# A change to a kernel

A Trainium2 kernel in Tile for eight cores. Each change is traced through the code before it is run; then its result is given, and at the end why.

## The inputs

From the reference program:

~~~python
kernel_name = 'mk_decoder_preln_d1_seqx_r8_3f6fa4'
~~~

The reference program's inputs, by name, type and shape, before any split over the cores:

~~~text
x: bfloat16 [16, 256, 128]
ctx_1024: bfloat16 [16, 64, 128]
L0_attn_Wq: bfloat16 [128, 128]
L0_attn_Wk: bfloat16 [128, 128]
L0_attn_Wv: bfloat16 [128, 128]
L0_attn_Wo: bfloat16 [128, 128]
L0_attn_gamma: bfloat16 [128]
L0_attn_beta: bfloat16 [128]
L0_xattn_Wk: bfloat16 [128, 128]
L0_xattn_Wv: bfloat16 [128, 128]
L0_xattn_bv: bfloat16 [128]
L0_xattn_Wq: bfloat16 [128, 128]
L0_xattn_bq: bfloat16 [128]
L0_xattn_Wo: bfloat16 [128, 128]
L0_xattn_bo: bfloat16 [128]
L0_ffn_Wr: bfloat16 [128, 8]
L0_ffn_br: bfloat16 [8]
L0_ffn_W1: bfloat16 [8, 128, 512]
L0_ffn_b1: bfloat16 [8, 512]
L0_ffn_W2: bfloat16 [8, 512, 128]
L0_ffn_b2: bfloat16 [8, 128]
~~~

## The kernel

This version passes the check below.

~~~python
import math
from contextlib import nullcontext
from concourse import mybir
from concourse.libnrt import PhysicalAddress, get_dma_mask_from_physical, logical_to_physical_core_id
from concourse.masks import make_identity
BF = mybir.dt.bfloat16
I32 = mybir.dt.int32
HIGH = 1e25
F32 = mybir.dt.float32
ALU = mybir.AluOpType
ACT = mybir.ActivationFunctionType
AX = mybir.AxisListType
_C8 = ("core_a", "core_b", "hbm")
def input_shard_spec():
    return {"x": (_C8, None, None), "ctx_1024": (_C8, None, None)}
def kernel(tc, ins, outs):
    nc = tc.nc
    out = outs[0]
    from contextlib import ExitStack
    with ExitStack() as es:
        const = es.enter_context(tc.sbuf_pool(name="const", bufs=1))
        work = es.enter_context(tc.sbuf_pool(name="work", bufs=2))
        hp = es.enter_context(tc.sbuf_pool(name="hp", bufs=6))
        psb = es.enter_context(tc.psum_pool(name="psb", bufs=2))
        psa = es.enter_context(tc.psum_pool(name="psa", bufs=2))
        psm = es.enter_context(tc.psum_pool(name="psm", bufs=1))
        alt = es.enter_context(tc.sbuf_pool(name="alt", bufs=2))
        chk = const.tile([128, 2, 34, 1], F32, name="chk")
        turn = [0]
        def mmb(b):
            def alloc(shape, dt=F32):
                return psm.tile(shape, dt, name="mm%d" % b, tag="mm%d" % b, bufs=1)
            return alloc
        def mm(shape, dt=F32):
            turn[0] ^= 1
            return mmb(turn[0])(shape, dt)
        def acc(shape, dt=F32):
            return psa.tile(shape, dt, name="acc", tag="acc")
        def vcopy(o, i):
            nc.vector.tensor_copy(o, i)
        def acopy(o, i):
            nc.scalar.copy(o, i)
        zt = const.tile([128, 128], BF, name="zt")
        nc.vector.memset(zt[:], 0.0)
        ident = const.tile([128, 128], BF, name="ident")
        make_identity(nc, ident[:])
        ones = const.tile([1, 128], BF, name="ones")
        nc.vector.memset(ones[:], 1.0)
        eps = const.tile([128, 1], F32, name="eps")
        nc.vector.memset(eps[:], 1e-5)
        vxs = [const.tile([128, 2, 16, 9], BF, name="vx%d" % b) for b in range(2)]
        vx1one = vxs[1][:, 0, :, 8]
        xn3 = const.tile([128, 4, 128], BF, name="xn3")
        for b in range(2):
            nc.vector.memset(vxs[b][:, :, :, 8:9], 1.0)
        nc.vector.memset(xn3[:, :, 0:1], 1.0)
        vo = const.tile([128, 2, 129], BF, name="vo")
        nc.gpsimd.memset(vo[:], 0.0)
        for b in range(2):
            nc.gpsimd.memset(vo[64 * b : 64 * b + 64, b, 128:129], 1.0)
        halves = [const.tile([128, 8, 256], BF, name="every%d" % g) for g in range(2)]
        for t in halves:
            nc.vector.memset(t[:], 0.0)
        everys = [halves[n // 2][64 * (n % 2) : 64 * (n % 2) + 64] for n in range(4)]
        flags = const.tile([1, 8, 16], BF, name="flags")
        with tc.block(schedule_with_timeline_sim=True):
            nc.scalar.preload_act_table_set("natural_log_exp_and_others")
            x_sb = const.tile([128, 4, 128], BF, name="x_sb")
            for g in range(2):
                nc.sync.dma_start(out=x_sb[:, 2 * g : 2 * g + 2, :], in_=ins["x"][:, 128 * g : 128 * g + 128, :].rearrange("b q d -> q b d"))
            xp = const.tile([128, 4, 128], BF, name="xp")
            wraw = {}
            def load_w(k, eng):
                wt = const.tile([128, 128], BF, name="raw_" + k)
                eng.dma_start(out=wt[:], in_=ins["L0_" + k][:, :])
                wraw[k] = wt
            load_w("attn_Wk", nc.scalar)
            load_w("attn_Wq", nc.sync)
            load_w("attn_Wv", nc.scalar)
            load_w("xattn_Wv", nc.scalar)
            ctx_sb = const.tile([128, 128], BF, name="ctx_sb")
            nc.sync.dma_start(out=ctx_sb[:], in_=ins["ctx_1024"].rearrange("b s d -> (b s) d"))
            load_w("xattn_Wk", nc.sync)
            load_w("xattn_Wq", nc.sync)
            load_w("attn_Wo", nc.sync)
            for g in range(2):
                for j in range(2):
                    nc.sync.dma_start(
                        out=xp[64 * j : 64 * j + 64, 2 * g : 2 * g + 2, :],
                        in_=ins["x"][:, 128 * g + j : 128 * g + 128 : 2, :].rearrange("b q d -> q b d"),
                    )
            load_w("xattn_Wo", nc.sync)
            def colvec(k):
                t = const.tile([128, 1], BF, name="c_" + k)
                nc.gpsimd.dma_start(out=t[:], in_=ins["L0_" + k].rearrange("(p o) -> p o", o=1))
                return t
            gam = colvec("attn_gamma")
            bet = colvec("attn_beta")
            bq = colvec("xattn_bq")
            bv = colvec("xattn_bv")
            bo = const.tile([1, 128], BF, name="bo")
            nc.gpsimd.dma_start(out=bo[:], in_=ins["L0_xattn_bo"].rearrange("(o p) -> o p", o=1))
            w1 = const.tile([128, 8, 512], BF, name="w1")
            w1r = const.tile([128, 8, 512], BF, name="w1r")
            w2 = const.tile([128, 8, 4, 128], BF, name="w2")
            wr = const.tile([128, 8], BF, name="wr")
            wrr = const.tile([128, 8], BF, name="wrr")
            b2 = const.tile([8, 128], BF, name="b2")
            nc.sync.dma_start(out=wr[:], in_=ins["L0_ffn_Wr"][:, :])
            nc.sync.dma_start(out=wrr[:], in_=ins["L0_ffn_Wr"][0:1, :].to_broadcast([128, 8]))
            nc.sync.dma_start(out=b2[:], in_=ins["L0_ffn_b2"][:, :])
            for h in range(2):
                s = slice(4 * h, 4 * h + 4)
                nc.sync.dma_start(out=w1[:, s, :], in_=ins["L0_ffn_W1"][s].rearrange("e d f -> d e f"))
                nc.sync.dma_start(
                    out=w1r[:, s, :], in_=ins["L0_ffn_W1"][s, 0:1].rearrange("e d f -> d e f").to_broadcast([128, 4, 512])
                )
                nc.sync.dma_start(out=w2[:, s, :, :], in_=ins["L0_ffn_W2"][s].rearrange("e (p k) d -> p e k d", k=4))
            hm = const.tile([128, 4], F32, name="hm")
            nc.vector.tensor_reduce(hm[:], ident[:].rearrange("p (g j w) -> p j g w", g=4, j=4), axis=AX.XY, op=ALU.add)
            kdiv = const.tile([128, 8], F32, name="kdiv")
            for k in range(8):
                nc.gpsimd.memset(kdiv[:, k : k + 1], 1.0 / (k + 1))
            mhalf = const.tile([128, 2], F32, name="mhalf")
            nc.gpsimd.memset(mhalf[:], -0.5)
            nc.gpsimd.tensor_tensor(mhalf[:], kdiv[:, 3:5], mhalf[:], op=ALU.pow)
            nc.gpsimd.memset(mhalf[:], -0.5)
            smask = const.tile([128, 32], F32, name="smask")
            nc.gpsimd.memset(smask[:], 1.0)
            nc.gpsimd.memset(smask[:, 0::8], 0.0)
            tri = const.tile([128, 128], BF, name="tri")
            nc.gpsimd.memset(tri[:], 1.0)
            nc.gpsimd.affine_select(
                out=tri[:], in_=tri[:], pattern=[[1, 2], [2, 64]], compare_op=ALU.is_ge, fill=0.0, base=0, channel_multiplier=-1
            )
            cmat = const.tile([128, 128], BF, name="cmat")
            nc.vector.tensor_scalar(cmat[:], ident[:], -1.0 / 128.0, None, op0=ALU.add)
            sel = const.tile([8, 4, 128], BF, name="sel")
            nc.vector.tensor_copy(sel[:], ident[0:8, 4:8].unsqueeze(2).to_broadcast([8, 4, 128]))
            betb = const.tile([128, 128], BF, name="betb")
            nc.gpsimd.tensor_copy(betb[:], bet[:].to_broadcast([128, 128]))
            def big2w(shape, dt):
                return psb.tile(shape, dt, name="big", tag="big")
            def transposed(src, pool=mm):
                p = pool([128, 128], BF)
                nc.tensor.transpose(p[:], src, ident[:])
                return p
            def wT(k, perm=False, ev=vcopy, pool=mm):
                p = transposed(wraw[k][:], pool)
                t = const.tile([128, 128], BF, name="T_" + k)
                if perm:
                    ev(t[:].rearrange("p (h d) -> p h d", h=16), p[:].rearrange("p (d h) -> p h d", h=16))
                else:
                    ev(t[:], p[:])
                return t
            def stats(src, name, pool):
                st = work.tile([128, 2, 6], F32, name="st_" + name)
                mv = work.tile([128, 2, 2], F32, name="mv_" + name)
                rs = work.tile([128, 2], F32, name="rs_" + name)
                for i in range(2):
                    nc.vector.bn_stats(st[:, i, :], src(i))
                    nc.vector.bn_aggr(mv[:, i, :], st[:, i, :])
                if not pool:
                    nc.scalar.activation(rs[:], mv[:, :, 1], ACT.Ln, bias=eps[:])
                    nc.scalar.activation(rs[:], rs[:], ACT.Exp, scale=-0.5)
                else:
                    ve = work.tile([128, 2], F32, name="ve_" + name)
                    vlast[name] = nc.vector.tensor_scalar(ve[:], mv[:, :, 1], 1e-5, None, op0=ALU.add)
                    nc.gpsimd.tensor_tensor(rs[:], ve[:], mhalf[:], op=ALU.pow)
                return mv, rs
            def apply_ln(dst, src, mv, rs, i):
                nc.vector.tensor_scalar(dst, src, mv[:, i, 0:1], rs[:, i : i + 1], op0=ALU.subtract, op1=ALU.mult)
            def to_T(srcs, name, mm, ev=vcopy):
                dst = work.tile([128, 256], BF, name="T_" + name)
                p = mm([128, 256], BF)
                for i in range(2):
                    plast["T"] = nc.tensor.transpose(p[:, i * 128 : (i + 1) * 128], srcs(i), ident[:])
                ev(dst[:], p[:])
                return dst
            W = {}
            roots, clamps, slast, plast = {}, {}, {}, {}
            kTs, qms, vlast = {}, {}, {}
            def ln1(b):
                xn1 = work.tile([128, 2, 128], BF, name="xn1")
                mv, rs = stats(lambda i: x_sb[:, 2 * b + i, :], "x1", False)
                for i in range(2):
                    apply_ln(xn1[:, i, :], x_sb[:, 2 * b + i, :], mv, rs, i)
                return to_T(lambda i: xn1[:, i, :], "x1", mm)
            def qkv_proj(g, xT):
                xq = xT[:].rearrange("p (b q j) -> p b j q", b=2, j=2)
                kT = work.tile([128, 2, 128], BF, name="kT")
                qm = work.tile([128, 4, 256], BF, name="qm")
                qb = work.tile([128, 256], BF, name="qb")
                pk = mm([128, 256])
                nc.tensor.matmul(pk[:], lhsT=W["kT"][:], rhs=xT[:], start=True, stop=True)
                pq = mm([128, 256])
                nc.tensor.matmul(pq[:], lhsT=W["qT"][:], rhs=xq, start=True, stop=True)
                vcopy(kT[:].rearrange("p b t -> p (b t)"), pk[:])
                if g == 0:
                    for j in range(2):
                        nc.scalar.activation(qm[:, j, :], pq[:], ACT.Copy, scale=hm[:, j : j + 1])
                qev = nc.vector.tensor_copy(qb[:], pq[:])
                for j in range(2 if g == 0 else 0, 4):
                    qev = nc.vector.tensor_scalar(qm[:, j, :], qb[:], hm[:, j : j + 1], None, op0=ALU.mult)
                pv = acc([128, 2, 128])
                for b in range(2):
                    nc.tensor.matmul(pv[:, b, :], lhsT=xT[:, b * 128 : (b + 1) * 128], rhs=W["vT"][:], start=True, stop=True)
                with tc.issue_after(qev.ins):
                    vlast[g] = nc.vector.tensor_copy(vxs[g][:, :, :, 0:8], pv[:].rearrange("p t (h d) -> p t h d", d=8))
                kTs[g], qms[g] = kT, qm
            def attn(g, hooks=(), safe=False):
                pv = acc([128, 2, 16, 9])
                hooks = list(hooks)
                scs = {}
                if g == 0:
                    steps = [
                        [[(4 * (2 * w + v) + j, b, 0) for b in range(2) for j in js] for v in range(2)]
                        for w, js in ((0, (0,)), (1, (0, 1)), (0, (1, 2)), (1, (2, 3)), (0, (3,)))
                    ]
                else:
                    steps = [
                        [[(4 * (2 * w + v) + j, b, s) for s in (1, 0) for j in (jj, jj + 1)] for v in range(2)]
                        for jj in (0, 2) for w in range(2) for b in range(2)
                    ]
                def scores(n):
                    sc = psb.tile([128, 2, 4, 128], F32, name="big", tag="big")
                    w = len(steps[n][0])
                    at = 0
                    while at < w:
                        h, b, s = steps[n][0][at]
                        m = 2 if at + 1 < w and steps[n][0][at + 1][1:] == (b, s) else 1
                        for u in range(2):
                            h = steps[n][u][at][0]
                            r = slice(32 * (h // 4), 32 * (h // 4) + 32)
                            slast[g] = nc.tensor.matmul(
                                sc[:, u, at : at + m, :], lhsT=kTs[s][r, b, :],
                                rhs=qms[g][r, h % 4 : h % 4 + m, b * 128 : (b + 1) * 128], start=True, stop=True,
                            )
                        at += m
                    scs[n] = sc
                def pv_of(n, pt):
                    for u in range(2):
                        for at, (h, b, s) in enumerate(steps[n][u]):
                            if s == g:
                                nc.tensor.matmul(pv[:, b, h, :], lhsT=pt[:, u, at, :], rhs=vxs[g][:, b, h, :], start=True, stop=(g == 0))
                                if g == 1:
                                    nc.tensor.matmul(pv[:, b, h, :], lhsT=pt[:, u, at + 2, :], rhs=vxs[0][:, b, h, :], start=False, stop=True)
                def probs(pt, n):
                    for u in range(2):
                        for at, (h, b, s) in enumerate(steps[n][u]):
                            if s != g:
                                continue
                            r = slice(32 * (h // 4), 32 * (h // 4) + 32)
                            p = mm([128, 2, 128])
                            for s2 in range(g + 1):
                                nc.tensor.matmul(
                                    p[:, s2, :], lhsT=qms[g][r, h % 4, b * 128 : (b + 1) * 128], rhs=kTs[s2][r, b, :], start=True, stop=True
                                )
                            z = alt.tile([128, 2, 128], F32, name="z")
                            if g == 1:
                                vcopy(z[:, 0, :], p[:, 0, :])
                            nc.vector.tensor_tensor(z[:, g, :], p[:, g, :], hide[:], op=ALU.add)
                            zf = z[:, 0 : g + 1, :].rearrange("p s t -> p (s t)")
                            top = alt.tile([128, 1], F32, name="top")
                            nc.vector.tensor_reduce(top[:], zf, axis=AX.X, op=ALU.max)
                            nc.vector.tensor_scalar(zf, zf, top[:], None, op0=ALU.subtract)
                            pr = alt.tile([128, 2, 128], BF, name="pr")
                            nc.scalar.activation(pr[:, 0 : g + 1, :], z[:, 0 : g + 1, :], ACT.Exp, scale=1.0 / math.sqrt(8.0))
                            for s2 in range(g + 1):
                                vcopy(pt[:, u, at + (2 if s2 < g else 0), :], transposed(pr[:, s2, :])[:])
                if not safe:
                    scores(0)
                    scores(1)
                for n in range(len(steps)):
                    pt = hp.tile([128, 2, 4, 128], BF, name="pt", tag="pt", bufs=8)
                    w = len(steps[n][0])
                    if safe:
                        probs(pt, n)
                        pv_of(n, pt)
                        continue
                    nc.scalar.activation(pt[:, :, 0:w], scs.pop(n)[:, :, 0:w], ACT.Exp, scale=1.0 / math.sqrt(8.0))
                    for u in range(2):
                        nd = w if g == 0 else 2
                        dg = pt[:, u, 0:nd]
                        if u == 1:
                            nc.vector.tensor_tensor(dg, dg, tri[:].unsqueeze(1).to_broadcast([128, nd, 128]), op=ALU.mult)
                        else:
                            nc.gpsimd.affine_select(
                                out=dg, in_=dg, pattern=[[0, nd], [1, 2], [2, 64]], compare_op=ALU.is_ge,
                                fill=0.0, base=0, channel_multiplier=-1,
                            )
                    if hooks:
                        hooks.pop(0)()
                    if n + 2 < len(steps):
                        scores(n + 2)
                    pv_of(n, pt)
                assert not hooks
                rsum = chk[:, g, 0:32, :].rearrange("p (i h) o -> p i h o", i=2)
                if safe:
                    rsum = alt.tile([128, 2, 16, 1], F32, name="rsum")[:]
                qkv = work.tile([128, 2, 128], BF, name="qkv")
                nc.vector.reciprocal(rsum, pv[:, :, :, 8:9])
                vlast["qkv"] = nc.vector.tensor_tensor(
                    qkv[:].rearrange("p i (h d) -> p i h d", d=8), pv[:, :, :, 0:8], rsum.to_broadcast([128, 2, 16, 8]), op=ALU.mult
                )
                return qkv
            sc2 = 1.0 / math.sqrt(128.0)
            def chain(b, qkv, safe=False, hook=None):
                mm = mmb(b)
                qT = to_T(lambda i: qkv[:, i, :], "q", mm, acopy if b == 1 else vcopy)
                mv, rs = stats(lambda i: qkv[:, i, :], "q", b == 0)
                plast["q", b] = plast["T"]
                if hook:
                    hook()
                x2 = work.tile([128, 2, 128], F32, name="x2")
                p = mm([128, 2, 128])
                for i in range(2):
                    plast["x2", b] = nc.tensor.matmul(p[:, i, :], lhsT=qT[:, i * 128 : (i + 1) * 128], rhs=W["wc"][:], start=True, stop=True)
                for i in range(2):
                    nc.vector.scalar_tensor_tensor(
                        x2[:, i, :], p[:, i, :], rs[:, i : i + 1], W["xb"][:, 2 * b + i, :], op0=ALU.mult, op1=ALU.add
                    )
                mv, rs = stats(lambda i: x2[:, i, :], "x2", pool=True)
                xn2 = work.tile([128, 2, 128], BF, name="xn2")
                for i in range(2):
                    apply_ln(xn2[:, i, :], x2[:, i, :], mv, rs, i)
                xn2T = to_T(lambda i: xn2[:, i, :], "x2", mm)
                px = work.tile([128, 128], BF, name="px")
                p = mm([128, 128])
                if safe:
                    for i in range(2):
                        r = slice(64 * i, 64 * i + 64)
                        nc.tensor.matmul(p[:, r], lhsT=xn2T[:, i * 128 : (i + 1) * 128], rhs=W["A"][:, r], start=True, stop=False)
                        nc.tensor.matmul(p[:, r], lhsT=bqb[:], rhs=kpT[:, r], start=False, stop=True)
                    z = alt.tile([128, 2, 64], F32, name="zx")
                    top = alt.tile([128, 2], F32, name="topx")
                    nc.vector.tensor_reduce(top[:], p[:].rearrange("p (b s) -> p b s", b=2), axis=AX.X, op=ALU.max)
                    for i in range(2):
                        nc.vector.tensor_scalar(z[:, i, :], p[:, 64 * i : 64 * i + 64], top[:, i : i + 1], None, op0=ALU.subtract)
                    pr = alt.tile([128, 128], BF, name="prx")
                    nc.scalar.activation(pr[:], z[:].rearrange("p b s -> p (b s)"), ACT.Exp, scale=sc2)
                    vcopy(px[:], transposed(pr[:], mm)[:])
                else:
                    for i in range(2):
                        r = slice(64 * i, 64 * i + 64)
                        nc.tensor.matmul(p[r, :], lhsT=W["A"][:, r], rhs=xn2T[:, i * 128 : (i + 1) * 128], start=True, stop=True)
                    nc.scalar.activation(px[:], p[:], ACT.Exp, scale=sc2, bias=W["cb"][:])
                x3 = work.tile([128, 2, 128], F32, name="x3")
                pv = mm([128, 2, 129])
                plast["pv", b] = nc.tensor.matmul(pv[:], lhsT=px[:], rhs=vo[:], start=True, stop=True)
                rx = alt.tile([128, 2, 1], F32, name="rx")[:] if safe else chk[:, b, 32:34, :]
                nc.vector.reciprocal(rx, pv[:, :, 128:129])
                for i in range(2):
                    nc.vector.scalar_tensor_tensor(x3[:, i, :], pv[:, i, 0:128], rx[:, i, :], x2[:, i, :], op0=ALU.mult, op1=ALU.add)
                mv, rs = stats(lambda i: x3[:, i, :], "x3", b == 1)
                for i in range(2):
                    apply_ln(xn3[:, 2 * b + i, 1:128], x3[:, i, 1:128], mv, rs, i)
                xn3T = to_T(lambda i: xn3[:, 2 * b + i, :], "x3", mm, acopy if b == 0 else vcopy)
                plast["x3", b] = plast["T"]
                return x3, xn3T
            def gates(b, xn3T):
                mm = mmb(b)
                pr = mm([128, 2, 8])
                for i in range(2):
                    nc.tensor.matmul(pr[:, i, :], lhsT=xn3T[:, i * 128 : (i + 1) * 128], rhs=wr[:], start=True, stop=True)
                sh = [128, 2, 8]
                v = nc.vector
                zs = work.tile(sh, F32, name="zs")
                for i in range(2):
                    v.max(zs[:, i, :], pr[:, i, :])
                cz = work.tile([128, 2, 2, 8], F32, name="cz")
                cs = work.tile([128, 2, 2, 8], F32, name="cs")
                zo = work.tile(sh, F32, name="zo")
                top = zs[:, :, 0:1].to_broadcast(sh)
                v.tensor_tensor(cz[:, 0], zs[:], top, op=ALU.subtract)
                v.tensor_tensor(cz[:, 1], cz[:, 0], cz[:, 0], op=ALU.mult)
                v.tensor_tensor(zo[:], pr[:], top, op=ALU.subtract)
                v.tensor_tensor_scan(
                    cs[:].rearrange("p q i k -> p (q i k)"), smask[:], cz[:].rearrange("p q i k -> p (q i k)"), 0.0, op0=ALU.mult, op1=ALU.add
                )
                kd = kdiv[:].rearrange("p (o k) -> p o k", o=1).to_broadcast(sh)
                mean = work.tile(sh, F32, name="mean")
                dk = work.tile(sh, F32, name="dk")
                dl = work.tile(sh, F32, name="dl")
                v.tensor_tensor(mean[:], cs[:, 0], kd, op=ALU.mult)
                v.scalar_tensor_tensor(dk[:], cs[:, 1], -4.0, kd, op0=ALU.add, op1=ALU.mult)
                v.tensor_tensor(dl[:], mean[:], mean[:], op=ALU.mult)
                v.tensor_tensor(dl[:], dl[:], dk[:], op=ALU.subtract)
                clamps[b] = v.tensor_scalar(dl[:], dl[:], 1e-18, None, op0=ALU.max)
                nc.scalar.activation(dl[:], dl[:], ACT.Ln)
                roots[b] = nc.scalar.activation(dl[:], dl[:], ACT.Exp, scale=0.5)
                off = work.tile(sh, F32, name="off")
                sup = work.tile(sh, F32, name="sup")
                ts = work.tile([128, 2, 1], F32, name="ts")
                v.tensor_tensor(off[:], mean[:], cz[:, 0], op=ALU.subtract)
                v.tensor_scalar(mean[:], mean[:], 4.0, None, op0=ALU.add)
                v.tensor_tensor(sup[:], dl[:], off[:], op=ALU.is_ge)
                v.tensor_tensor(mean[:], mean[:], dl[:], op=ALU.subtract)
                v.tensor_tensor(sup[:], sup[:], mean[:], op=ALU.mult)
                v.tensor_reduce(ts[:, :, 0], sup[:], axis=AX.X, op=ALU.max)
                v.scalar_tensor_tensor(zo[:], zo[:], 4.0, ts[:].to_broadcast(sh), op0=ALU.add, op1=ALU.subtract)
                for i in range(2):
                    v.scalar_tensor_tensor(zo[:, i], zo[:, i], 0.0, zo[:, i], op0=ALU.max, op1=ALU.mult, accum_out=ts[:, i])
                gb = work.tile(sh, BF, name="gb")
                g = gb if b == 0 else work.tile(sh, F32, name="g")
                v.scalar_tensor_tensor(sup[:], ts[:].to_broadcast(sh), 1e-9, zo[:], op0=ALU.mult, op1=ALU.is_lt)
                clamps["g"] = v.reciprocal(ts[:], ts[:])
                for i in range(2):
                    v.scalar_tensor_tensor(g[:, i], zo[:, i], ts[:, i], sup[:, i], op0=ALU.mult, op1=ALU.mult)
                if b == 1:
                    vcopy(gb[:], g[:])
                pg = mm([8, 256], BF)
                for i in range(2):
                    nc.tensor.transpose(pg[:, i * 128 : (i + 1) * 128], gb[:, i, :], ident[:])
                gT = work.tile([8, 256], BF, name="gT")
                vcopy(gT[:], pg[:])
                return g, gT
            def ffn0(x3, xn3T, g, gT, safe=False):
                ob = work.tile([128, 2, 128], BF, name="ob")
                hts, st = {}, {}
                def up(e):
                    ph = psb.tile([128, 4, 256], F32, name="big", tag="big")
                    for k in range(4):
                        nc.tensor.matmul(ph[:, k, :], lhsT=w1[:, e, k::4], rhs=xn3T[:], start=True, stop=True)
                    hts[e] = hp.tile([128, 4, 256], BF, name="ht", tag="ht", bufs=12)
                    with tc.issue_after(roots[0].ins) if e == 2 and not safe else nullcontext():
                        nc.scalar.activation(hts[e][:], ph[:], ACT.Relu)
                def gate(e):
                    yg = hp.tile([128, 2, 128], BF, name="yg", tag="yg", bufs=8)
                    with tc.issue_after(clamps[1].ins) if e >= 4 and not safe else nullcontext():
                        nc.vector.tensor_tensor(yg[:], st["y", e][:], g[:, :, e : e + 1].to_broadcast([128, 2, 128]), op=ALU.mult)
                    o = ob[:] if e == 7 else hp.tile([128, 2, 128], F32, name="sum", tag="sum", bufs=5)[:]
                    nc.gpsimd.tensor_tensor(o, yg[:], st["sum"], op=ALU.add)
                    st["sum"] = o
                def down(e):
                    ht = hts.pop(e)
                    if e % 2 == 0:
                        st["y"] = acc([128, 2, 2, 128])
                    yy = st["y", e] = st["y"][:, e % 2]
                    for i in range(2):
                        for k in range(4):
                            nc.tensor.matmul(
                                yy[:, i, :], lhsT=ht[:, k, i * 128 : (i + 1) * 128], rhs=w2[:, e, k, :], start=(k == 0), stop=(k == 3)
                            )
                up(0)
                up(1)
                yield ob
                for e in range(8):
                    if e + 2 < 8:
                        up(e + 2)
                    down(e)
                    if e == 1:
                        p = mmb(0)([128, 2, 128])
                        for i in range(2):
                            nc.tensor.matmul(p[:, i, :], lhsT=gT[:, i * 128 : (i + 1) * 128], rhs=b2[:], start=True, stop=True)
                        o = hp.tile([128, 2, 128], F32, name="sum", tag="sum", bufs=5)
                        nc.vector.tensor_tensor(o[:], p[:], x3[:], op=ALU.add)
                        st["sum"] = o[:]
                    if e % 2 == 1:
                        gate(e - 1)
                        gate(e)
                    yield ob
            def ffn1(x3, xn3T, g, gT, safe=False):
                obs = [work.tile([128, 128], BF, name="ob1%d" % i) for i in range(2)]
                hts = {}
                xg = work.tile([128, 4, 128], BF, name="xg")
                sums, odd, late = [x3[:, i, :] for i in range(2)], [None], [None]
                def total():
                    return hp.tile([128, 128], F32, name="sum1", tag="sum1", bufs=8)
                def up(n):
                    i, q = divmod(n, 4)
                    ph = psb.tile([128, 2, 4, 128], F32, name="big", tag="big")
                    for j in range(2):
                        for k in range(4):
                            nc.tensor.matmul(
                                ph[:, j, k, :], lhsT=w1[:, 2 * q + j, k::4], rhs=xg[:, 2 * q + j - 4, :] if n >= 6 else xn3T[:, i * 128 : (i + 1) * 128], start=True, stop=True
                            )
                    hts[n] = hp.tile([128, 2, 4, 128], BF, name="ht", tag="ht", bufs=12)
                    with tc.issue_after(roots[1].ins) if n == 1 and not safe else nullcontext():
                        nc.scalar.activation(hts[n][:], ph[:], ACT.Relu)
                def step(n):
                    i, q = divmod(n, 4)
                    ht = hts.pop(n)
                    ys = []
                    if n == 3:
                        p = mmb(1)([128, 4, 128])
                        for e in range(4):
                            nc.tensor.matmul(p[:, e, :], lhsT=sel[:, e, :], rhs=gT[:, 128:256], start=True, stop=True)
                        for e in (0, 2):
                            nc.vector.tensor_tensor(
                                xg[:, e : e + 2, :], p[:, e : e + 2, :], xn3T[:, 128:256].unsqueeze(1).to_broadcast([128, 2, 128]), op=ALU.mult
                            )
                    if n >= 6:
                        if n == 6:
                            late[0] = mmb(1)([128, 128])
                            nc.tensor.matmul(late[0][:], lhsT=gT[:, 128:256], rhs=b2[:], start=True, stop=False)
                        for j in range(2):
                            for k in range(4):
                                nc.tensor.matmul(
                                    late[0][:], lhsT=ht[:, j, k, :], rhs=w2[:, 2 * q + j, k, :], start=False, stop=(n == 7 and j + k == 4)
                                )
                        if n == 7:
                            nc.vector.tensor_tensor(obs[1][:], late[0][:], sums[1], op=ALU.add)
                        return
                    for j in range(2):
                        if j == 0:
                            y = (mmb(0) if n % 3 == 2 else acc)([128, 3, 128])
                            if n == 3:
                                nc.tensor.matmul(y[:, 2, :], lhsT=gT[:, 0:128], rhs=b2[:], start=True, stop=True)
                        for k in range(4):
                            nc.tensor.matmul(y[:, j, :], lhsT=ht[:, j, k, :], rhs=w2[:, 2 * q + j, k, :], start=(k == 0), stop=(k == 3))
                        ys.append(y[:, j, :])
                        if j == 1:
                            if n == 3:
                                o = total()
                                nc.vector.tensor_tensor(o[:], y[:, 2, :], odd[0], op=ALU.add)
                                odd[0] = o[:]
                            for y1 in ys:
                                e = 2 * q + j + 1 - len(ys)
                                o = obs[i] if e == 7 else total()
                                ys = ys[1:]
                                if i == 0 and e == 7:
                                    both = total()
                                    nc.vector.tensor_tensor(both[:], sums[0], odd[0], op=ALU.add)
                                    sums[0] = both[:]
                                chain = odd if i == 0 and e in (1, 3, 5) else sums
                                if chain is odd and e == 1:
                                    nc.vector.tensor_scalar(o[:], y1, g[:, i, e : e + 1], None, op0=ALU.mult)
                                else:
                                    nc.vector.scalar_tensor_tensor(o[:], y1, g[:, i, e : e + 1], chain[i], op0=ALU.mult, op1=ALU.add)
                                chain[i] = o[:]
                up(0)
                up(1)
                yield obs
                for n in range(8):
                    if n + 2 < 8:
                        up(n + 2)
                    step(n)
                    yield obs
            W["kT"] = wT("attn_Wk", ev=acopy)
            W["qT"] = wT("attn_Wq", ev=acopy)
            xT0 = ln1(0)
            W["vT"] = wT("attn_Wv", perm=True)
            qkv_proj(0, xT0)
            xT1 = ln1(1)
            wk2T = const.tile([128, 3, 128], BF, name="wk2T")
            p = psb.tile([128, 3, 128], BF, name="big", tag="big")
            for n, src in enumerate([ctx_sb, wraw["xattn_Wk"], wraw["xattn_Wv"]]):
                nc.tensor.transpose(p[:, n, :], src[:], ident[:])
            acopy(wk2T[:], p[:])
            ctxT, k2T, v2T = (wk2T[:, n, :] for n in range(3))
            woT_f = const.tile([128, 2, 128], BF, name="woT_f")
            woT = const.tile([128, 128], BF, name="woT")
            kpT = const.tile([128, 128], BF, name="kpT")
            vT2 = const.tile([128, 128], BF, name="vT2")
            o2T = woT_f[:, 1, :]
            def prep_kv():
                p = acc([128, 2, 128], BF)
                for n, src in enumerate([wraw["attn_Wo"], wraw["xattn_Wo"]]):
                    nc.tensor.transpose(p[:, n, :], src[:], ident[:])
                vcopy(woT_f[:], p[:])
                nc.vector.tensor_scalar(woT[:], woT_f[:, 0, :], gam[:], None, op0=ALU.mult)
                p = acc([128, 2, 128])
                nc.tensor.matmul(p[:, 0, :], lhsT=k2T, rhs=ctxT, start=True, stop=True)
                nc.tensor.matmul(p[:, 1, :], lhsT=v2T, rhs=ctxT, start=True, stop=True)
                vcopy(kpT[:], p[:, 0, :])
                nc.vector.tensor_scalar(vT2[:], p[:, 1, :], bv[:], None, op0=ALU.add)
            def prep_A():
                p = mmb(0)([128, 129])
                nc.tensor.matmul(p[:, 0:128], lhsT=wraw["xattn_Wq"][:], rhs=kpT[:], start=True, stop=True)
                nc.tensor.matmul(p[:, 128:129], lhsT=kpT[:], rhs=bq[:], start=True, stop=True)
                W["A"] = const.tile([128, 128], BF, name="A")
                vcopy(W["A"][:], p[:, 0:128])
                W["cb"] = const.tile([128, 1], F32, name="cb")
                nc.vector.tensor_scalar(W["cb"][:], p[:, 128:129], sc2, None, op0=ALU.mult)
            def prep_o():
                p = mm([128, 2, 128])
                nc.tensor.matmul(p[:, 0, :], lhsT=cmat[:], rhs=woT[:], start=True, stop=True)
                nc.tensor.matmul(p[:, 1, :], lhsT=betb[:], rhs=woT_f[:, 0, :], start=True, stop=True)
                W["wc"] = const.tile([128, 128], BF, name="wc")
                vcopy(W["wc"][:], p[:, 0, :])
                W["xb"] = const.tile([128, 4, 128], F32, name="xb")
                nc.vector.tensor_tensor(W["xb"][:], p[:, 1, :].unsqueeze(1).to_broadcast([128, 4, 128]), xp[:], op=ALU.add)
            def prep_vo():
                p = mmb(1)([128, 128])
                nc.tensor.matmul(p[:], lhsT=vT2[:], rhs=o2T, start=True, stop=False)
                nc.tensor.matmul(p[:], lhsT=ones[:], rhs=bo[:], start=False, stop=True)
                vlast["vo"] = p
            def fill_vo():
                with tc.issue_after(vlast["q"].ins):
                    for b in range(2):
                        r = slice(64 * b, 64 * b + 64)
                        nc.vector.tensor_copy(vo[r, b, 0:128], vlast["vo"][r, :])
            def fold_wr():
                with tc.issue_after(vlast[1].ins):
                    nc.vector.tensor_tensor(wr[:], wr[:], wrr[:], op=ALU.subtract)
                nc.sync.dma_start(out=wr[0:1], in_=ins["L0_ffn_br"].rearrange("(o p) -> o p", o=1))
            def fold_w1(h):
                s = slice(4 * h, 4 * h + 4)
                with tc.issue_after(ve0[h].ins):
                    for e in range(4 * h, 4 * h + 4):
                        nc.vector.tensor_tensor(w1[:, e, :], w1[:, e, :], w1r[:, e, :], op=ALU.subtract)
                nc.sync.dma_start(out=w1[0:1, s], in_=ins["L0_ffn_b1"][s].rearrange("(o e) f -> o e f", o=1))
            def behind(f):
                def run():
                    with tc.issue_after(slast[0].ins):
                        f()
                return run
            qkv0 = attn(0, [behind(lambda: qkv_proj(1, xT1)), behind(prep_kv), prep_o, lambda: (prep_A(), prep_vo())])
            fold_wr()
            x3_0, xn3T_0 = chain(0, qkv0, hook=fill_vo)
            ve0 = [vlast["q"], vlast["x2"]]
            gates0 = gates(0, xn3T_0)
            qkv1 = attn(1)
            fold_w1(0)
            fold_w1(1)
            x3_1, xn3T_1 = chain(1, qkv1)
            gates1 = gates(1, xn3T_1)
            idle = psb.tile([128, 128], F32, name="big", tag="big")
            for place, count in ((None, 8), (("pv", 0), 16), (("q", 1), 8), (("x2", 1), 8), (("x3", 0), 5)):
                with tc.issue_after(plast[place].ins) if place else nullcontext():
                    for _ in range(count):
                        nc.tensor.matmul(idle[:], lhsT=zt[:], rhs=zt[:], start=True, stop=True)
            steps0 = ffn0(x3_0, xn3T_0, *gates0)
            steps1 = ffn1(x3_1, xn3T_1, *gates1)
            for _ in range(7):
                next(steps0)
            next(steps1)
            for ob0 in steps0:
                pass
            fine = work.tile([128, 68], BF, name="fine")
            flat = chk[:].rearrange("p g n o -> p (g n o)")
            low = work.tile([128, 68], F32, name="low")
            nc.gpsimd.tensor_scalar(low[:], flat, HIGH, None, op0=ALU.is_lt)
            nc.gpsimd.tensor_scalar(fine[:], flat, 1.0 / HIGH, None, op0=ALU.is_gt)
            nc.gpsimd.tensor_tensor(fine[:], fine[:], low[:], op=ALU.mult)
            okp = work.tile([128, 1], BF, name="okp")
            nc.vector.tensor_reduce(okp[:], fine[:], axis=AX.X, op=ALU.min)
            p = mmb(0)([1, 16])
            nc.tensor.matmul(p[:], lhsT=okp[:], rhs=vx1one, start=True, stop=True)
            bad = work.tile([1, 16], BF, name="bad")
            nc.vector.tensor_scalar(bad[:], p[:], 127.5, None, op0=ALU.is_lt)
            for _ in range(3):
                next(steps1)
        whole = [[t[:] for t in halves] + [flags[:]], [list(range(8))]]
        def to_first(parts, cc):
            for arm in tc.SwitchCoreId([mybir.EngineType.Pool], n=256):
                rank = arm.logical % 8
                cores = [logical_to_physical_core_id(arm.logical - rank + r, arm.node_id_4, trn_type="TRN2") for r in range(8)]
                masks = [get_dma_mask_from_physical(c, cores[0]) for c in cores]
                first = PhysicalAddress.from_phys(cores[0])
                for n, ob in parts:
                    for j in range(2):
                        cc.remote_dma(
                            everys[n][:, rank, 128 * j : 128 * j + 128], ob[64 * j : 64 * j + 64], remote_sem=cc.sems[n],
                            dma_engine_mask=masks[rank], pid=first.pnc, routing_id=first.rid,
                        )
                if rank == 0:
                    for n, ob in parts:
                        cc.wait_inc(cc.sems[n], 2 * sum(m.bit_count() for m in masks), acquire=[everys[n]])
        def store(n):
            g, i = divmod(n, 2)
            nc.sync.dma_start(
                out=out[i::2, 128 * g : 128 * g + 128, :].rearrange("r (q j) d -> q r (j d)", j=2), in_=everys[n]
            )
        with tc.collective(replica_groups=whole[1], shared_outs=whole[0], sems=5) as cc:
            to_first([(i, ob0[:, i, :]) for i in range(2)], cc)
            cc.remote_dma_broadcast_einops(flags[:], bad[:], remote_sem=cc.sems[4], repeat="R p f -> S p R f")
            cc.wait_inc(cc.sems[4], 16, acquire=[flags[:]])
            with tc.block(schedule_with_timeline_sim=True):
                obs1 = next(steps1)
            to_first([(2, obs1[0])], cc)
            for i in range(3):
                store(i)
            with tc.block(schedule_with_timeline_sim=True):
                for obs1 in steps1:
                    pass
            flag = work.tile([1, 1], I32, name="flag")
            nc.vector.tensor_reduce(flag[:], flags[:, :, 0], axis=AX.X, op=ALU.max)
            unsafe = nc.values_load(flag[0:1, 0:1], min_val=0, max_val=1)
            to_first([(3, obs1[1])], cc)
            store(3)
        with tc.If(unsafe != 0, preferred_fallthrough_block=False):
            hide = const.tile([128, 128], F32, name="hide")
            nc.gpsimd.memset(hide[:], 0.0)
            for j in range(2):
                h = hide[64 * j : 64 * j + 64, :]
                nc.gpsimd.affine_select(out=h, in_=h, pattern=[[-1, 128]], compare_op=ALU.is_ge, fill=-1e30, base=j, channel_multiplier=2)
            bqb = const.tile([128, 128], BF, name="bqb")
            vcopy(bqb[:], bq[:].to_broadcast([128, 128]))
            work = alt
            res = []
            for g, ffn in ((0, ffn0), (1, ffn1)):
                x3, xn3T = chain(g, attn(g, safe=True), safe=True)
                for ob in ffn(x3, xn3T, *gates(g, xn3T), safe=True):
                    pass
                res.append(ob)
            with tc.collective(replica_groups=whole[1], shared_outs=whole[0], sems=4) as cc:
                for n in range(4):
                    for j in range(2):
                        ob = res[0][:, n, :] if n < 2 else res[1][n - 2][:]
                        cc.remote_dma_broadcast_einops(
                            everys[n][:, :, 128 * j : 128 * j + 128], ob[64 * j : 64 * j + 64],
                            remote_sem=cc.sems[n], repeat="R p f -> S p R f",
                        )
                for n in range(4):
                    cc.wait_inc(cc.sems[n], 32, acquire=[everys[n]])
                    store(n)
~~~

## The check

Each version is built for the chip and then run in the instruction-level simulator with its race detector on. The run must end, and the outputs must be finite and agree with the reference within bounds. A version can fail by a data race, a semaphore race, a deadlock, NaN or inf, wrong values, a read of memory that it has not written, or a refusal by the build. The simulator fills memory that was never written with NaN and refuses most reads of bytes that still belong to an earlier tile. Tile gives a tile its slot at its first write; tiles of one tag take their slots in the order in which the code first writes them, while other ready work may be reordered; a deadlock over slots is found when the kernel is built.

## Change 1, to the kernel above

~~~diff
--- before.py
+++ after.py
@@ -59,8 +59,6 @@
         for b in range(2):
             nc.gpsimd.memset(vo[64 * b : 64 * b + 64, b, 128:129], 1.0)
         halves = [const.tile([128, 8, 256], BF, name="every%d" % g) for g in range(2)]
-        for t in halves:
-            nc.vector.memset(t[:], 0.0)
         everys = [halves[n // 2][64 * (n % 2) : 64 * (n % 2) + 64] for n in range(4)]
         flags = const.tile([1, 8, 16], BF, name="flags")
         with tc.block(schedule_with_timeline_sim=True):
@@ -658,11 +656,14 @@
                 if rank == 0:
                     for n, ob in parts:
                         cc.wait_inc(cc.sems[n], 2 * sum(m.bit_count() for m in masks), acquire=[everys[n]])
-        def store(n):
-            g, i = divmod(n, 2)
-            nc.sync.dma_start(
-                out=out[i::2, 128 * g : 128 * g + 128, :].rearrange("r (q j) d -> q r (j d)", j=2), in_=everys[n]
-            )
+        def store(ns):
+            for arm in tc.SwitchCoreId([mybir.EngineType.SP], n=256):
+                if arm.logical % 8 == 0:
+                    for n in ns:
+                        g, i = divmod(n, 2)
+                        nc.sync.dma_start(
+                            out=out[i::2, 128 * g : 128 * g + 128, :].rearrange("r (q j) d -> q r (j d)", j=2), in_=everys[n]
+                        )
         with tc.collective(replica_groups=whole[1], shared_outs=whole[0], sems=5) as cc:
             to_first([(i, ob0[:, i, :]) for i in range(2)], cc)
             cc.remote_dma_broadcast_einops(flags[:], bad[:], remote_sem=cc.sems[4], repeat="R p f -> S p R f")
@@ -670,8 +671,7 @@
             with tc.block(schedule_with_timeline_sim=True):
                 obs1 = next(steps1)
             to_first([(2, obs1[0])], cc)
-            for i in range(3):
-                store(i)
+            store((0, 1, 2))
             with tc.block(schedule_with_timeline_sim=True):
                 for obs1 in steps1:
                     pass
@@ -679,7 +679,7 @@
             nc.vector.tensor_reduce(flag[:], flags[:, :, 0], axis=AX.X, op=ALU.max)
             unsafe = nc.values_load(flag[0:1, 0:1], min_val=0, max_val=1)
             to_first([(3, obs1[1])], cc)
-            store(3)
+            store((3,))
         with tc.If(unsafe != 0, preferred_fallthrough_block=False):
             hide = const.tile([128, 128], F32, name="hide")
             nc.gpsimd.memset(hide[:], 0.0)
@@ -705,4 +705,4 @@
                         )
                 for n in range(4):
                     cc.wait_inc(cc.sems[n], 32, acquire=[everys[n]])
-                    store(n)
+                    store((n,))
~~~

### Trace

1. The diff, hunk by hunk.
 - Hunk 1 drops `nc.vector.memset(t[:], 0.0)` over both `halves` tiles (`every0`, `every1`, [128, 8, 256] BF, one const slot each).
 - Hunk 2 makes `store` take a tuple and wraps the DMA in `tc.SwitchCoreId([mybir.EngineType.SP], n=256)`, issuing only under `arm.logical % 8 == 0`. The access patterns of `out` and `everys[n]` are unchanged.
 - Hunk 3 turns three calls into `store((0, 1, 2))`, still after `to_first([(2, obs1[0])], cc)`.
 - Hunk 4 turns `store(3)` into `store((3,))`.
 - Hunk 5 does the same in the fallback, inside `tc.If(unsafe != 0, ...)`.

2. Who writes `everys[n]` before rank 0 reads it? For part n, each rank r sends `everys[n][:, rank, 128 * j : 128 * j + 128]` from `ob[64 * j : 64 * j + 64]`.
 - Trip r=0, j=0 writes slot 0, columns 0..127, on 64 partitions; j=1 writes columns 128..255. r=3 fills slot 3, and r=7, j=1 fills slot 7, columns 128..255.
 - Eight slots of 256 columns make 2048 elements per partition, which is the whole of `everys[n]`.
 - `everys[0]` is partitions 0..63 of `every0` and `everys[1]` is 64..127; `every1` holds n=2 and n=3 likewise. On rank 0 every byte that the store reads is therefore delivered by a sender, and the zeros were all overwritten there.

3. Does the rank 0 read come after the landing?
 - The Pool arm of rank 0 runs `cc.wait_inc(cc.sems[n], 2 * sum(m.bit_count() for m in masks), acquire=[everys[n]])`. The factor 2 counts the two j transfers from each of eight ranks.
 - The switch test `rank = arm.logical % 8`, `rank == 0`, is the same predicate as the new SP test, so each core that stores has also waited.
 - The acquire names the tile region that the SP DMA reads, so the tracked dependence from Pool to SP remains. n=0 and n=1 use sems 0 and 1, n=2 uses sem 2, n=3 uses sem 3; `flags` keeps sem 4. No count moves.

4. What did the memsets serve on ranks 1 to 7? No sender targets those cores: `pid=first.pnc` and `routing_id=first.rid` name `cores[0]`. The old unguarded store there read the zeros. Without both the zeros and a guard, it would read memory never written. The guard closes this: for rank 5, `5 % 8 == 0` is false and no DMA issues. In the main path no instruction other than the store reads `everys` locally.

5. Does the loss of the first local write leave the tiles without a slot or a common address?
 - Both tiles stand in `shared_outs=whole[0]`, built as `[t[:] for t in halves] + [flags[:]]`. `flags` already has no memset; its only writes are remote, and it is read by `tensor_reduce` after `acquire=[flags[:]]`. It takes the same route that `halves` takes now.
 - The const pool gives each name its own slot with `bufs=1`, so no earlier tile's bytes can be there under the same tag.
 - All cores build the same program, so addresses agree. Each half costs 8*256*2 = 4096 bytes per partition before and after; space does not grow.

6. The memset also ordered the start: a peer's write had to come after the zeroing on rank 0. With no zeroing there is no local write for a remote one to race with. The first collective still declares these outputs, so removing a writer removes an edge and its cause together.

7. The outputs of ranks 1 to 7: are they needed? In the passing code those ranks stored zeros in the main path, and zeros cannot agree with the reference. So the compared result must be the one that rank 0 stores. Whether some finiteness test looks at the other cores' unwritten `out` is not printed; that stays a residual doubt.
 - On rank 0 coverage of `out` is full: n=0 writes rows 0,2,..,14 and positions 0..127, n=1 the odd rows, n=2 and n=3 positions 128..255.

8. Can a DMA inside arms upset the semaphore totals? On a non-root core the DMA's +16 does not happen.
 - The final `tc.If` already held `store(n)` without an Else, so a conditionally issued SP DMA existed in the passing kernel. The Pool switch already had arms of unequal length, since the rank 0 arm alone holds `wait_inc`.
 - The operands are legal: SP issues a plain bf16 SBUF to DRAM copy with partitions in dim 0. How the switch reconciles arms that issue nothing is left out; the printed precedents point to it being handled, without proving it for this engine.

9. Can `store((0, 1, 2))` wait in a cycle? As one unit it may hold n=0 and n=1 until sem 2 is met. Sem 2 needs each core's Pool to send `obs1[0]`, made by `next(steps1)` on PE, Act, Vector and Pool, with nothing later on SP feeding it. The weight loads on SP, and `fold_w1`'s `w1[0:1, s]` DMAs, are all earlier in the code. SP waiting longer therefore stalls nobody whose progress it needs.

10. The fallback: the second collective makes every core write into every core's `everys`.
 - On rank 0 these follow reads by the first stores. Those reads stay tracked accesses to `halves`, and the second `tc.collective` again lists them in `shared_outs`, so its readiness depends on them. Ranks 1 to 7 now have no prior read at all.
 - Eight senders and two j fill all slots before `cc.wait_inc(cc.sems[n], 32, acquire=[everys[n]])`, outside any arm, and then `store((n,))` runs. A switch nested in an If is a new form; no printed line forbids it.

11. Weighing. The riskiest new access is rank 0's SP read of tiles with no local initialisation, closed by the full fill of step 2 and the acquire of step 3. The read on other cores is closed by `arm.logical % 8 == 0`. What remains is builder handling of an SP switch with empty arms, nested in an If, and unwritten outputs on the other cores. Neither yields a demonstrated fault, so the version is expected to pass.

Verdict before the run: it passes the check (chance of passing: 77 in 100).

### Result

The version passed the check.

## Why change 1 passed

A near version read memory that it had not written, or went out of bounds:

~~~text
concourse.bass_interp.WorkerFailure: Worker process crashed during simulation: 3 (exit code 1), 5 (exit code 1)
Worker 3 raised RuntimeError: Attempt to read data for sbuf tensor every0_137 (id: 15) accessed memory that's uninitialized
(The other workers' errors are in this exception's `raised`, and on stderr.)
~~~

From that version to this one:

~~~diff
--- before.py
+++ after.py
@@ -657,9 +657,12 @@
                     for n, ob in parts:
                         cc.wait_inc(cc.sems[n], 2 * sum(m.bit_count() for m in masks), acquire=[everys[n]])
-        def store(n):
-            g, i = divmod(n, 2)
-            nc.sync.dma_start(
-                out=out[i::2, 128 * g : 128 * g + 128, :].rearrange("r (q j) d -> q r (j d)", j=2), in_=everys[n]
-            )
+        def store(ns):
+            for arm in tc.SwitchCoreId([mybir.EngineType.SP], n=256):
+                if arm.logical % 8 == 0:
+                    for n in ns:
+                        g, i = divmod(n, 2)
+                        nc.sync.dma_start(
+                            out=out[i::2, 128 * g : 128 * g + 128, :].rearrange("r (q j) d -> q r (j d)", j=2), in_=everys[n]
+                        )
         with tc.collective(replica_groups=whole[1], shared_outs=whole[0], sems=5) as cc:
             to_first([(i, ob0[:, i, :]) for i in range(2)], cc)
@@ -669,6 +672,5 @@
                 obs1 = next(steps1)
             to_first([(2, obs1[0])], cc)
-            for i in range(3):
-                store(i)
+            store((0, 1, 2))
             with tc.block(schedule_with_timeline_sim=True):
                 for obs1 in steps1:
@@ -678,5 +680,5 @@
             unsafe = nc.values_load(flag[0:1, 0:1], min_val=0, max_val=1)
             to_first([(3, obs1[1])], cc)
-            store(3)
+            store((3,))
         with tc.If(unsafe != 0, preferred_fallthrough_block=False):
             hide = const.tile([128, 128], F32, name="hide")
@@ -704,3 +706,3 @@
                 for n in range(4):
                     cc.wait_inc(cc.sems[n], 32, acquire=[everys[n]])
-                    store(n)
+                    store((n,))
~~~

The easiest place to break is a non-root core's read of `everys[n]`. `to_first` addresses only `cores[0]` (`pid=first.pnc`), so on ranks 1 to 7 the removed `nc.vector.memset(t[:], 0.0)` was the only main-path writer of `halves`.

The near version kept the unguarded `nc.sync.dma_start(... in_=everys[n])` on every core. Workers 3 and 5 crashed; the one error printed, worker 3's, is a read of `every0`, memory "that's uninitialized". The message does not name the instruction, but only `store(0)` and `store(1)` read `every0`. The version under test puts that DMA under `if arm.logical % 8 == 0`, so those cores issue no such read.

On rank 0, eight ranks and two values of j write 8 × 256 columns, all of `everys[n]`. `cc.wait_inc(..., acquire=[everys[n]])` executes nothing itself. By the settled rule for collectives, it makes this core's later reads of that buffer wait for the declared count. The SP store is such a read. It stands after the Pool switch, where a dependent waits for the largest count over the arms. The guard and the complete fill therefore replace the zeros.

The deciding rule, that never-written SBUF must as a rule not be read, comes from the check's description and the message. What the near version would store on a chip was not run.

The trace in hindsight. The forecast was right. Step 4 decided it: no sender targets ranks 1 to 7, and the guard stops their read. The near version's message confirms the hazard named there.

Step 3 is false in "each core that stores has also waited" and "the tracked dependence from Pool to SP remains". By default `cc.wait_inc` holds no engine; the SP DMA waits itself, as a later read of the `acquire=` buffer. Step 10 repeats the error where the slots fill "before" `cc.wait_inc`, and that line is inside the `tc.If` arm, not "outside any arm". Step 9 is also false in naming Pool among the engines that make `obs1[0]`: `ffn1` issues only on PE, Act and Vector, and Pool only sends the result; its conclusion does not change.

Step 8 leaned on precedents for how the builder handles an SP switch with empty arms. The pass settles for this check that such a switch builds, also inside the `tc.If`, and that step 7's doubt about unwritten outputs on the other cores causes no failure. Whether the run entered the fallback is not shown.

To carry over. When a change removes the initial fill of a buffer that peers write remotely, list for each core who still writes it, and check that every core without a writer also issues no read of it.
